# A change to a kernel

A Trainium2 kernel in raw Bass. Each change is traced through the code before it is run; then its result is given, and at the end why.

## The inputs

From the reference program:

~~~python
kernel_name = 'mk_conv_attn_hybrid_d2_conv_nhwc256_r4_432037'
~~~

The reference program's inputs, by name, type and shape:

~~~text
x: float32 [4, 16, 16, 64]
L0_conv_offset_w: float32 [3, 3, 64, 27]
L0_conv_offset_b: float32 [1, 1, 1, 27]
L0_conv_dcn_weight: float32 [64, 64, 3, 3]
L1_attn_w_qkv: float32 [768, 64]
L1_attn_w_out: float32 [64, 256]
L1_attn_b_out: float32 [64]
L1_attn_w1: float32 [256, 64]
L1_attn_wv: float32 [256, 64]
L1_attn_w2: float32 [64, 256]
L1_attn_ln1_g: float32 [64]
L1_attn_ln1_b: float32 [64]
L1_attn_ln2_g: float32 [64]
L1_attn_ln2_b: float32 [64]
L1_ffn_U_i: float32 [64, 64]
L1_ffn_V_i: float32 [64, 64]
L1_ffn_b_i: float32 [64]
L1_ffn_U_f: float32 [64, 64]
L1_ffn_V_f: float32 [64, 64]
L1_ffn_b_f: float32 [64]
L1_ffn_U_c: float32 [64, 64]
L1_ffn_V_c: float32 [64, 64]
L1_ffn_b_c: float32 [64]
L1_ffn_U_o: float32 [64, 64]
L1_ffn_V_o: float32 [64, 64]
L1_ffn_b_o: float32 [64]
~~~

## The kernel

This version passes the check below. Parts that the changes do not touch are left out, as marked.

~~~python
from contextlib import ExitStack
import numpy as np
import concourse.bass as bass
from concourse import mybir
F32 = mybir.dt.float32
BF16 = mybir.dt.bfloat16
ALU = mybir.AluOpType
ACT = mybir.ActivationFunctionType
AX = mybir.AxisListType
P = 128
B, SIDE, C = 4, 16, 64
N = SIDE * SIDE
TAPS = 9
OFFS = 3 * TAPS
OFFS2 = 2 * OFFS
ZC = TAPS * C // 2
HALVES = N // P
NHEADS, HD = 8, 32
HG = NHEADS * HD // P
HPG = NHEADS // HG
DFF = 256
FT = DFF // P
TT = 32
NT = N // TT
STEPS = TT
HC = C // 2
RING = 2 * STEPS
HATS_AT = 3
BATCH = 3
TOKENS_AT = (4, 7, 10)
CHANNELS_AT = (5, 8, 11)
KEYS_AT = (4, 7, 10)
VALUES_AT = (6, 9)
SLOTS = 2 * BATCH
TURNS = 3
SOON = 2
UNIT_RING = 4
FIRST = -9
EXP_SHIFT = 20.0
HEADS = (11, 19)
FIRST_TILE_FROM = 18
RESIDUALS = 16
PROJECT = 18
SUMMED = 21
WIDEN = 20
GELU = 20
PROJECTED = 19
GATED = 22
PRODUCT = 23
NARROW = 24
NARROWED = 26
STATS = (21, 26, 28)
AGGR = (22, 26, 29)
CENTRED = (24, 27)
SCALED = (25, 28, 30)
CELL_INPUT = 30
CELL_READY = 31
LEAD = 32
OUT_LAG = 2
GN_EPS = LN_EPS = 1e-5
COLS_LOAD = 4608
COLS_GROUPS = 4096
NS_STEP = 780
NS_FILL = 54
MOST = 3 * 512
COLS_EARLY = 512
NS_SCORES, NS_TURN, NS_WEIGH, NS_QUERIES = 570, 300, 320, 580
NS_PROJECT, NS_WIDEN, NS_NARROW, NS_INPUT, NS_PRELOAD, NS_STATES = 430, 545, 420, 140, 600, 210
K_ID, K_PAIR = 0, P
K_BASE = K_PAIR + P
K_GRID = K_BASE + HALVES * TAPS * 2
K_MASK = K_GRID + SIDE
K_END = K_MASK
CW_OW, CW_OB = 0, TAPS * OFFS2
CW_END = CW_OB + 1
AW_QKV, AW_OUT, AW_W1, AW_WV = 0, 768, 768 + HG * C, 768 + HG * C + DFF
AW_W2 = AW_WV + DFF
AW_BO = AW_W2 + FT * C
AW_END = AW_BO + 1
LW_V, LW_U, LW_END = 0, 3 * C, 6 * C
VEC_BO, VEC_G1, VEC_B1, VEC_G2, VEC_B2 = range(5)
def hybrid_kernel(nc, x_fm2, x_fm, conv_w, dcn_w, attn_w, lstm_w, vecs, consts, out):
    ctx = ExitStack()
    with ctx:
        def sb(name, shape, dt=F32):
            return ctx.enter_context(nc.sbuf_tensor(name, shape, dt))
        def bank(name):
            return ctx.enter_context(nc.psum_tensor(name, [P, 512], F32))
        def sem(name):
            return ctx.enter_context(nc.semaphore(name))
        X2 = sb("X2", [P, 2, N])
        X = sb("X", [C, B, N])
        CW = sb("CW", [P, CW_END])
        DW = sb("DW", [P, 2, TAPS * C])
        AW = sb("AW", [P, AW_END])
        LW = sb("LW", [C + 1, LW_END])
        VEC = sb("VEC", [P, 5, C])
        K = sb("K", [P, K_END])
# ... lines 99 to 102 left out
        OW = CW[:, CW_OW:CW_OB].rearrange("p (t o) -> p t o", t=TAPS)
        OB = CW[0:OFFS2, CW_OB:CW_OB + 1]
# ... lines 105 to 110 left out
        XN = sb("XN", [P, 2, SIDE + 2, SIDE + 2])
        XC = sb("XC", [P, 2, N])
        OM = sb("OM", [OFFS2, 2, N])
        POS = sb("POS", [P, 2, B, TAPS, HALVES])
        MK = sb("MK", [P, B, TAPS, HALVES])
        HAT = sb("HAT", [P, 2, B, TAPS, HALVES, SIDE])
        A = sb("A", [P, SLOTS, HALVES, N])
        AT = sb("AT", [P, SLOTS, 2, HALVES, P])
        Z = sb("Z", [P, 2, B, TAPS, C])
# ... lines 120 to 125 left out
        YT = sb("YT", [P, B, HALVES, 2, C])
        Y = sb("Y", [P, NT, C])
        YB = sb("YB", [P, NT, C])
        TB = sb("TB", [P, NT, C])
        YF = sb("YF", [P, B, N])
        KF = sb("KF", [P, HG, B, N])
        V = sb("V", [P, B, HALVES, NHEADS * HD])
        QS = sb("QS", [P, HG, B, TT])
        nmax = sb("nmax", [P, UNIT_RING])
        rinv = sb("rinv", [P, UNIT_RING])
        E = sb("E", [P, UNIT_RING, N])
        ET = sb("ET", [P, 2, HALVES, P])
        O = sb("O", [P, HG, TT, B])
        AY = sb("AY", [P, P])
# ... lines 140 to 142 left out
        GE = sb("GE", [P, FT, P])
        FF = sb("FF", [P, FT, P])
        st = sb("st", [P, 3, 9])
        mv = sb("mv", [P, 3, 2])
        rs = sb("rs", [P, 3, 1])
        half_neg = sb("half_neg", [P, NT])
        T1 = sb("T1", [P, NT, C])
        LN3 = sb("LN3", [P, C])
        XT = sb("XT", [C + 1, NT, TT, B])
        VW = sb("VW", [P, 3, C])
        UW = sb("UW", [C + 1, 3, C])
        H = sb("H", [P, RING, B])
        SU = sb("SU", [C, B, 3])
        TO = sb("TO", [C, B])
        OUT = sb("OUT", [P, 2, C])
        FB = sb("FB", [P, 512], BF16)
        banks = [bank(f"bank{i}") for i in range(8)]
        b_misc, b_om, b_omt = banks[0], banks[1], banks[2]
        b_z = banks[3:8] + banks[0:1]
        b_at = banks[1:3] + banks[0:1]
        b_cv = banks[4:6]
        b_x, b_y, b_k = banks[3], banks[6], banks[7]
        b_c0, b_c1, b_cs, b_s0, b_s1, b_et, b_pv, b_t = banks
        b_cell = [b_c0, b_c1]
        b_s = [b_s0, b_s1]
        b_s_first = [b_s1, b_c1, b_et, b_s1, b_c1, b_s0, b_pv, b_t]
        b_et_first, b_pv_first, b_pv_last = b_cs, b_c0, b_et
        CS = b_cs[C:P, 0:3 * B].rearrange("p (b q) -> p b q", q=3)
        TC = b_cs[C:P, 3 * B:4 * B]
        GT = b_cs[0:C, 0:3 * B].rearrange("p (b q) -> p b q", q=3)
        ld_x, ld_x1, ld_cw, ld_dw, ld_aw, ld_lw, ld_k, ld_v, zeroed, fb_zero, cs_zero = (sem(n) for n in (
            "ld_x", "ld_x1", "ld_cw", "ld_dw", "ld_aw", "ld_lw", "ld_k", "ld_v", "zeroed", "fb_zero", "cs_zero"))
        eps_set = sem("eps_set")
        v_link = sem("v_link")
        gn_sent, gn_avg, gn_var, gn_rs, xn_done, xc_done = (sem(n) for n in (
            "gn_sent", "gn_avg", "gn_var", "gn_rs", "xn_done", "xc_done"))
        om_mm, om_low, om_sb, omt_done, mask_act, dist, hat_abs, hat_act = (sem(n) for n in (
            "om_mm", "om_low", "om_sb", "omt_done", "mask_act", "dist", "hat_abs", "hat_act"))
        z_mm, z_sb, a_done, at_mm, at_sb, cv_mm, t0f_done = (sem(n) for n in (
# ... lines 182 to 194 left out
        st_done = sem("st_done")
        lw_done, ig_mm, o_mm, gates, o_gate, u_done, cell, tanh_c, h_done = (sem(n) for n in (
            "lw_done", "ig_mm", "o_mm", "gates", "o_gate", "u_done", "cell", "tanh_c", "h_done"))
        out_mm, out_add, stored = (sem(n) for n in ("out_mm", "out_add", "stored"))
        block = ctx.enter_context(nc.Block())
        GROUPS = [(b, k) for b in range(B) for k in range(TAPS)]
        UNITS = [(hg, b) for hg in range(HG) for b in range(B)]
        NU = len(UNITS)
        LAST = NT * STEPS
        def start(m):
            return m * STEPS - LEAD
        def at(g):
            return [(m, g - start(m)) for m in range(NT) if (FIRST if m else FIRST_TILE_FROM) <= g - start(m) < LEAD]
        def leaving(g):
            m, o = divmod(g - OUT_LAG, STEPS)
            return m - 1 if o == 0 and 1 <= m <= NT else None
        SCORES_AT = [-3] + [2 * u - 1 for u in range(1, NU)]
        EXP_AT = [2 * u for u in range(NU)]
        SUM_AT = [2 * u + 1 for u in range(NU)]
        TURN_AT = [2 * u + 2 for u in range(NU)]
        TURNED_AT = [2 * u + 3 for u in range(NU)]
        WEIGH_AT = [2 * u + 4 for u in range(NU)]
        def queries_at(m):
            return -6 if m == 1 else -9
        EVERY = range(start(0) + FIRST_TILE_FROM, LAST + OUT_LAG + 2)
        def unit(m, u):
            return UNITS[u] if m else (u % HG, u // HG)
        def score_bank(m, u):
            return b_s[u % 2] if m else b_s_first[u]
        def turned_bank(m, u):
            return (b_et if m else b_s1 if u in (5, 7) else b_et_first)[:, 0:N]
        def sum_of(m, u):
            return score_bank(m, u)[:, N:N + 1]
        def normalised_on_pool(n):
            return n if n <= NU - 2 else max(NU, n) - 2
        def queries_ready(m):
            return B + m
        def gate_out(m, gate, rows, cols):
            half, place = ((0, 0), (0, P), (C, 0))[gate]
            return b_cell[m % 2][half + rows.start:half + rows.stop, place + cols.start:place + cols.stop]
        @block.sync
        def _(sp):
            sp.dma_start(X2[:], x_fm2).then_inc(ld_x, 16)
            sp.dma_start(CW[:], conv_w).then_inc(ld_cw, 16)
            sp.dma_start(DW[:], dcn_w).then_inc(ld_dw, 16)
            sp.dma_start(AW[:], attn_w).then_inc(ld_aw, 16)
            sp.dma_start(VEC[:], vecs.rearrange("(o v) c -> o v c", o=1).to_broadcast([P, 5, C])).then_inc(ld_v, 16)
            for b in range(B):
                sp.wait_ge(t0_sb, b + 1)
                for q in range(P // TT):
                    sp.dma_start(T0[b:P:B, q::P // TT, :], T0T[TT * q:TT * (q + 1), b, :, :]).then_inc(t0_moved, 16)
                sp.wait_ge(y_done, b + 1)
                for q in range(P // TT):
                    sp.dma_start(Y[b:P:B, q::P // TT, :], YT[TT * q:TT * (q + 1), b, :, 0, :]).then_inc(y_moved, 16)
            for m in range(NT):
                sp.wait_ge(out_add, m + 1)
                if m >= 1:
                    sp.wait_ge(stored, 16 * m)
                sp.dma_start(out[m], OUT[:, m % 2, :]).then_inc(stored, 16)
            sp.wait_ge(stored, NT * 16)
        @block.gpsimd
        def _(pool):
            nc.gpsimd.memset(XN[:], 0.0).then_inc(zeroed, 1)
            nc.gpsimd.memset(half_neg[:], -0.5).then_inc(zeroed, 1)
            nc.gpsimd.memset(H[:], 0.0).then_inc(zeroed, 1)
            nc.gpsimd.memset(VW[:], 0.0).then_inc(zeroed, 1)
            nc.gpsimd.memset(XT[:], 1.0).then_inc(zeroed, 1)
            nc.gpsimd.memset(SU[:], 1.0).then_inc(zeroed, 1)
            nc.gpsimd.memset(AY[:], 0.0).then_inc(zeroed, 1)
            pool.wait_ge(zeroed, 7)
            pool.wait_ge(gn_var, 1)
            nc.gpsimd.tensor_tensor(grs[:, :, 0], gvar[:, :, 0], half_neg[:, 0:2], ALU.pow).then_inc(gn_rs, 1)
            pool.wait_ge(ld_lw, 16)
            for g, s in ((0, 0.5), (1, 1.0), (2, 0.5)):
                nc.gpsimd.tensor_scalar(VW[0:C, g, :], LW[0:C, LW_V + C * g:LW_V + C * (g + 1)], 0.5 * s, None,
                                        ALU.mult).then_inc(lw_done, 1)
                nc.gpsimd.tensor_scalar(UW[:, g, :], LW[:, LW_U + C * g:LW_U + C * (g + 1)], s, None,
                                        ALU.mult).then_inc(lw_done, 1)
            def first_root(b):
                pool.wait_ge(ln0_mv, b + 1)
                nc.gpsimd.tensor_tensor(rs0[:, b, :], mv0[:, b, :, 1], half_neg[:, 0:HALVES], ALU.pow).then_inc(ln0_rs, 1)
            def residuals(m):
                if m == 0:
                    pool.wait_ge(ld_v, 16)
                    pool.wait_ge(y_moved, 16 * B * P // TT)
                nc.gpsimd.tensor_tensor(YB[:, m, :], Y[:, m, :], VEC[:, VEC_BO, :], ALU.add).then_inc(yb_done, 1)
                if m == 0:
                    pool.wait_ge(t0_moved, 16 * B * P // TT)
                nc.gpsimd.tensor_tensor(TB[:, m, :], T0[:, m, :], VEC[:, VEC_B2, :], ALU.add).then_inc(yb_done, 1)
            def inverse_root(m, j):
                i = 3 * m + j + 1
                pool.wait_ge(t_mv, i)
                nc.gpsimd.tensor_tensor(rs[:, j, :], mv[:, j, 1:2], half_neg[:, 0:1], ALU.pow).then_inc(t_rs, 1)
            def normalised(m, u):
                i = NU * m + u
                pool.wait_ge(e_inv, i + 1)
                r = i % UNIT_RING
                nc.gpsimd.tensor_scalar(E[:, r, :], E[:, r, :], rinv[:, r:r + 1], 1.0, ALU.mult, ALU.mult
                                        ).then_inc(e_norm, 1)
            for b in range(B):
                first_root(b)
            for u in range(NU - 2):
                normalised(0, u)
            residuals(0)
            for g in EVERY:
                for m, o in at(g):
                    if m > 0 and o == RESIDUALS:
                        residuals(m)
                    if m > 0 and o in SUM_AT:
                        normalised(m, SUM_AT.index(o))
                    if o in AGGR:
                        inverse_root(m, AGGR.index(o))
        @block.tensor
        def _(pe):
            def fill(cols, idle):
                while cols >= 128:
                    n = min(cols, 512)
                    nc.tensor.matmul(idle[:, 0:n], FB[:, 0:P], FB[:, 0:n], start=True, stop=True)
                    cols -= n
            pe.wait_ge(fb_zero, 1)
            fill(COLS_LOAD, banks[7])
            pe.wait_ge(ld_k, 16)
            pe.wait_ge(gn_sent, 2)
            nc.tensor.matmul(b_misc[:, 0:4], pair, gme[:].rearrange("p j s -> p (j s)"),
                             start=True, stop=True).then_inc(gn_avg, 1)
            fill(COLS_GROUPS, banks[7])
            pe.wait_ge(ld_cw, 16)
            pe.wait_ge(xn_done, 2)
            for t in range(TAPS):
                dy, dx = t // 3, t % 3
                r = slice(C * (t % 2), C * (t % 2) + OFFS2)
                mm = nc.tensor.matmul(b_om[r, :].rearrange("p (j y x) -> p j y x", j=2, y=SIDE), OW[:, t, :],
                                      XN[:, :, dy:dy + SIDE, dx:dx + SIDE], start=(t < 2), stop=(t >= TAPS - 2))
            mm.then_inc(om_mm, 1)
            def z(i):
                b, pt = divmod(i, 2)
                if i >= 3:
                    pe.wait_ge(z_sb, 2 * (i - 2))
                for m in range(2):
                    nc.tensor.matmul(b_z[2 * (i % 3) + m][:, 0:ZC],
                                     XC[:, b // 2, P * pt:P * (pt + 1)], DW[:, b % 2, ZC * m:ZC * (m + 1)],
                                     start=True, stop=True).then_inc(z_mm, 1)
            pe.wait_ge(ld_dw, 16)
            pe.wait_ge(xc_done, 2)
            z(0)
            for i in range(4):
                j, h = divmod(i, 2)
                if h == 0:
                    pe.wait_ge(om_sb, j + 1)
                mm = nc.tensor.transpose(b_omt[:, OFFS2 * i:OFFS2 * (i + 1)], OM[:, j, P * h:P * (h + 1)],
                                         ident[0:OFFS2, 0:OFFS2])
            mm.then_inc(omt_done, 1)
# ... lines 347 to 362 left out
            def gather(g):
                b, k = GROUPS[g]
                pe.wait_ge(at_sb, g + 1)
                if k == 0 and b >= 2:
                    pe.wait_ge(t0f_done, 2 * (b - 1))
                for pt in range(2):
                    mm = nc.tensor.matmul(b_cv[b % 2][C * pt:C * (pt + 1), 0:N], Z[:, pt, b, k, :],
                                          AT[:, g % SLOTS, pt, :, :], start=(k == 0), stop=(k == TAPS - 1))
                mm.then_inc(cv_mm, 1)
# ... lines 372 to 380 left out
            def channels(b):
                pe.wait_ge(y_done, b + 1)
                for h in range(HALVES):
                    mm = nc.tensor.transpose(b_x[:, P * h:P * (h + 1)], YT[:, b, h, :, :].rearrange("p d c -> p (d c)"),
                                             ident)
                mm.then_inc(yt_mm, 1)
            def keys_queries(b):
# ... lines 388 to 393 left out
                for hg in range(HG):
                    r = slice(C * hg, C * (hg + 1))
                    nc.tensor.matmul((b_y, b_k)[hg][:, 0:N], AW[r, AW_QKV + 256 + P * hg:AW_QKV + 256 + P * (hg + 1)],
                                     YF[r, b, :], start=True, stop=True).then_inc(k_mm, 1)
                for hg in range(HG):
                    if b == B - 1:
# ... lines 400 to 406 left out
            def values(b):
                pe.wait_ge(k_sb, 2 * (b + 1))
                pe.wait_ge(q_done, b + 1)
                for h in range(HALVES):
                    r = slice(C * h, C * (h + 1))
                    mm = nc.tensor.matmul((b_y, b_k)[h][:, 0:256], YF[r, b, P * h:P * (h + 1)],
                                          AW[r, AW_QKV + 512:AW_QKV + 768], start=True, stop=True)
                mm.then_inc(v_mm, 1)
            def queries(m):
                pe.wait_ge(et_sb, NU * m)
                pe.wait_ge(r_done, 2 * m - 1)
                for hg in range(HG):
                    mm = nc.tensor.matmul(b_et[:, P * hg:P * (hg + 1)], AW[0:C, AW_QKV + P * hg:AW_QKV + P * (hg + 1)],
                                          YF[0:C, :, TT * m:TT * (m + 1)], start=True, stop=True)
                mm.then_inc(q_mm, 1)
# ... lines 422 to 542 left out
            def project(m, hg):
                pe.wait_ge(o_done, HG * m + hg + 1)
                mm = nc.tensor.matmul(b_et[:, 0:C], O[:, hg, :, :].rearrange("p t b -> p (t b)"),
                                      AW[:, AW_OUT + C * hg:AW_OUT + C * (hg + 1)], start=(hg == 0), stop=(hg == HG - 1),
                                      skip_group_check=True)
                if hg == HG - 1:
                    mm.then_inc(y_mm, 1)
            def widen(m, part):
                dst = (b_t, b_pv)[part]
                pe.wait_ge(ay_done, m + 1)
                for j in range(FT):
                    w = AW_W1 + P * (FT * part + j)
                    mm = nc.tensor.matmul(dst[:, P * j:P * (j + 1)], AW[:, w:w + P], AY[:], start=True, stop=True)
                mm.then_inc(h_mm, 1)
            def narrow(m):
                pe.wait_ge(ff_done, m + 1)
                for j in range(FT):
                    mm = nc.tensor.matmul(b_t[:, 0:C], FF[:, j, :], AW[:, AW_W2 + C * j:AW_W2 + C * (j + 1)],
                                          start=(j == 0), stop=(j == FT - 1))
                mm.then_inc(ff_mm, 1)
            def turn_input(m):
                pe.wait_ge(ln3_done, m + 1)
                nc.tensor.transpose(b_t[0:C, 0:P], LN3[:], ident).then_inc(xt_mm, 1)
            def turn_states(m):
                pe.wait_ge(h_done, STEPS * (m + 1))
                pe.wait_ge(xt_done, min(m + 2, NT))
                r = slice(STEPS * (m % 2), STEPS * (m % 2) + STEPS)
                nc.tensor.transpose(b_t[:, 0:C], H[0:C, r, :].rearrange("p s b -> p (s b)"), ident[0:C, 0:C]
                                    ).then_inc(out_mm, 1)
            def preloaded(m, gate, steps, start):
                return nc.tensor.matmul(gate_out(m, gate, slice(0, C), slice(B * steps.start, B * steps.stop)),
                                        UW[:, gate, :], XT[:, m, steps, :].rearrange("p s b -> p (s b)"), start=start,
                                        stop=True, skip_group_check=True)
            def preload(m):
                pe.wait_ge(xt_done, m + 1)
                if m >= 2:
                    pe.wait_ge(gates, STEPS * (m - 1))
                    pe.wait_ge(o_gate, STEPS * (m - 1))
                else:
                    pe.wait_ge(lw_done, 6)
                    pe.wait_ge(zeroed, 7)
                for gate in range(3):
                    mm = preloaded(m, gate, slice(0, SOON if m == 0 else STEPS), gate != 1)
                    if m == 0 and gate:
                        mm.then_inc((ig_mm, o_mm)[gate - 1], 1)
            def preload_rest():
                pe.wait_ge(gates, 1)
                for gate in range(3):
                    if gate == 2:
                        pe.wait_ge(o_gate, 1)
                    preloaded(0, gate, slice(SOON, STEPS), False)
            def planned(g):
                ns = 0
                for m, o in at(g):
                    ns += NS_QUERIES * (o == queries_at(m)) + NS_SCORES * (o in SCORES_AT) + NS_WEIGH * (o in WEIGH_AT)
                    ns += NS_TURN * (o in TURN_AT) + NS_PROJECT * (o in (PROJECT, PROJECT + 1)) + NS_PROJECT // 2 * (o == PROJECT + 2)
                    ns += NS_WIDEN * (o in (WIDEN, WIDEN + 1)) + NS_NARROW * (o == NARROW)
                    ns += NS_INPUT * (o == CELL_INPUT) + NS_PRELOAD * (o == CELL_READY)
                return ns + NS_STATES * (leaving(g) is not None)
            def beside(g):
                for m, o in at(g):
                    if o == CELL_INPUT:
                        turn_input(m)
                    if o == CELL_READY:
                        preload(m)
                    if o == queries_at(m):
                        queries(m)
                    if m > 0 and o in SCORES_AT:
                        scores(m, SCORES_AT.index(o))
                    if m > 0 and o in WEIGH_AT:
                        weigh(m, WEIGH_AT.index(o))
                    if m > 0 and o in TURN_AT:
                        turn_probs(m, TURN_AT.index(o))
                    if o == PROJECT:
                        project_turned(m, 0)
                        (project_turned if m == 0 else project)(m, 1 if m == 0 else 0)
                    if o == PROJECT + 1:
                        (project if m == 0 else project_turned)(m, 0 if m == 0 else 1)
                    if o == PROJECT + 2:
                        project(m, 1)
                    if o == WIDEN:
                        widen(m, 0)
                    if o == WIDEN + 1:
                        widen(m, 1)
                    if o == NARROW:
                        narrow(m)
                if leaving(g) is not None:
                    turn_states(leaving(g))
            def gate_sums(m, s, gate):
                for r in (slice(0, HC), slice(HC, C)):
                    mm = nc.tensor.matmul(gate_out(m, gate, r, slice(B * s, B * (s + 1))), VW[0:C, gate, r],
                                          H[0:C, (STEPS * m + s - 1) % RING, :], start=False, stop=True,
                                          skip_group_check=True)
                return mm
            for g in EVERY:
                if 0 <= g < LAST:
                    m, s = divmod(g, STEPS)
                    if g >= 1:
                        pe.wait_ge(h_done, g)
                        gate_sums(m, s, 0)
                        gate_sums(m, s, 1).then_inc(ig_mm, 1)
                    else:
                        preload_rest()
                    idle = b_cell[(m + 1) % 2]
                    cols = min(P * ((NS_STEP - planned(g)) // NS_FILL), MOST)
                    if g == LAST - 1:
                        cols = 0
                    if g >= 1:
                        gate_sums(m, s, 2).then_inc(o_mm, 1)
                    fill(cols, idle)
                elif start(0) + PROJECT + 2 < g < start(0) + CELL_INPUT:
                    fill(COLS_EARLY if g < start(0) + NARROWED or g == start(0) + CELL_INPUT - 1 else MOST, b_cell[1])
                beside(g)
        @block.scalar
        def _(act):
            act.dma_start(K[:], consts).then_inc(ld_k, 16)
            act.dma_start(X[:], x_fm).then_inc(ld_x1, 16)
            act.dma_start(LW[:], lstm_w).then_inc(ld_lw, 16)
            nc.scalar.preload_act_table(ACT.Sigmoid)
            act.wait_ge(gn_rs, 1)
            act.wait_ge(xn_done, 2)
# ... lines 664 to 666 left out
            def z_out(i):
                b, pt = divmod(i, 2)
                for m in range(2):
                    act.wait_ge(z_mm, 2 * i + m + 1)
                    nc.scalar.copy(Z[:, pt, b, :, :].rearrange("p k f -> p (k f)")[:, ZC * m:ZC * (m + 1)],
                                   b_z[2 * (i % 3) + m][:, 0:ZC]).then_inc(z_sb, 1)
# ... lines 673 to 678 left out
            for i in range(4):
                j, h = divmod(i, 2)
                src = b_omt[:, OFFS2 * i:OFFS2 * (i + 1)].rearrange("p (b o) -> p b o", b=2)[:, :, 18:27]
                nc.scalar.activation(MK[:, 2 * j:2 * j + 2, :, h], src, ACT.Tanh, scale=0.5).then_inc(mask_act, 1)
            def hats_abs(b):
                v = HAT[:, :, b, :, :, :].rearrange("p d k h v -> p d (k h v)")
                act.wait_ge(dist, b + 1)
                nc.scalar.activation(v, v, ACT.Abs).then_inc(hat_abs, 1)
            def hats_relu(b):
                v = HAT[:, :, b, :, :, :].rearrange("p d k h v -> p d (k h v)")
                act.wait_ge(hat_abs, b + 1)
                nc.scalar.activation(v, v, ACT.Relu, bias=1.0, scale=-1.0).then_inc(hat_act, 1)
            z_out(1)
            z_out(2)
# ... lines 693 to 696 left out
            def tokens_out(b):
                act.wait_ge(t0_mm, b + 1)
                act.wait_ge(ln0_st, b + 1)
                nc.scalar.copy(T0T[:, b, :, :].rearrange("p h c -> p (h c)"), b_x[:, 0:P]).then_inc(t0_sb, 1)
            def channels_out(b):
                act.wait_ge(yt_mm, b + 1)
                nc.scalar.copy(YF[:, b, :], b_x[:, 0:N]).then_inc(yf_done, 1)
            def keys_out(b):
                for hg in range(HG if b < B - 1 else 1):
                    act.wait_ge(k_mm, 2 * b + hg + 1)
                    if hg == 0 and b < B - 1:
                        act.wait_ge(q_done, b + 1)
                    nc.scalar.copy(KF[:, hg, b, :], (b_y, b_k)[hg][:, 0:N]).then_inc(k_sb, 1)
            def values_out(b):
                act.wait_ge(v_mm, b + 1)
                for h in range(HALVES if b < B - 2 else 1):
                    nc.scalar.copy(V[:, b, h, :], (b_y, b_k)[h][:, 0:256]).then_inc(v_sb, 1)
            def exponents(m, u):
                i = NU * m + u
                act.wait_ge(s_max, i + 1)
                if i >= UNIT_RING:
                    act.wait_ge(et_mm, i - UNIT_RING + 1)
                r = i % UNIT_RING
                nc.scalar.activation(E[:, r, :], score_bank(m, u)[:, 0:N], ACT.Sigmoid, bias=nmax[:, r:r + 1],
                                     accum_out=sum_of(m, u)).then_inc(e_done, 1)
            def turned(m, u):
                i = NU * m + u
                act.wait_ge(et_mm, i + 1)
                if i >= 2:
                    act.wait_ge(pv_mm, i - 1)
                nc.scalar.copy(ET[:, i % 2, :, :].rearrange("p h q -> p (h q)"), turned_bank(m, u)
                               ).then_inc(et_sb, 1)
# ... lines 729 to 766 left out
                turned(0, u)
            def queries_out(m):
                act.wait_ge(q_mm, B + m)
                act.wait_ge(s_mm, NU * m)
                nc.scalar.mul(QS[:].rearrange("p g b t -> p (g b t)"), b_et[:, 0:2 * P], HD ** -0.5).then_inc(q_done, 1)
            def gelu(m):
                act.wait_ge(h_mm, 2 * m + 1)
                ge = GE[:].rearrange("p j q -> p (j q)")
                nc.scalar.activation(ge, b_t[:, 0:FT * P], ACT.Erf, scale=2 ** -0.5).then_inc(ge_done, 1)
            act.wait_ge(zeroed, 7)
            for g in EVERY:
                if 0 <= g < LAST:
                    m, s = divmod(g, STEPS)
                    act.wait_ge(ig_mm, g + 1)
                    nc.scalar.activation(GT[:, :, 1:3].rearrange("p b g -> p g b"),
                                         b_cell[m % 2][0:C, 0:2 * P].rearrange("p (g s b) -> p g s b", g=2, b=B)[:, :, s, :],
                                         ACT.Tanh).then_inc(gates, 1)
                    act.wait_ge(o_mm, g + 1)
                    nc.scalar.activation(TO[:], gate_out(m, 2, slice(0, C), slice(B * s, B * (s + 1))), ACT.Tanh
                                         ).then_inc(o_gate, 1)
                    act.wait_ge(cell, g + 1)
                    nc.scalar.activation(TC, CS[:, :, 2], ACT.Tanh, scale=0.5).then_inc(tanh_c, 1)
                for m, o in at(g):
                    if m > 0 and o == queries_at(m) + 1:
                        queries_out(m)
                    if m > 0 and o in EXP_AT:
                        exponents(m, EXP_AT.index(o))
                    if m > 0 and o in TURNED_AT:
                        turned(m, TURNED_AT.index(o))
                    if o == PROJECTED:
                        act.wait_ge(yf_mm, m + 1)
# ... lines 798 to 802 left out
        def _(dve):
            def link(ins, n=[0]):
                n[0] += 1
                ins.then_inc(v_link, 1)
                dve.wait_ge(v_link, n[0])
            nc.vector.memset(FB[:], 0.0).then_inc(fb_zero, 1)
            for tile, added in ((gstat[:], N * GN_EPS), (st0[:].rearrange("p b h s -> p (b h) s"), C * LN_EPS),
                                (st[:], C * LN_EPS)):
# ... lines 811 to 818 left out
                ins = nc.vector.bn_aggr(gmv[:, j, :], gstat[:, j, :])
            link(ins)
            nc.vector.tensor_copy(gme[:, :, 0:1], gmv[:, :, 0:1]).then_inc(gn_sent, 1)
            link(nc.vector.tensor_tensor(gsq[:], gmv[:, :, 0:1], gmv[:, :, 0:1], ALU.mult))
            nc.vector.tensor_tensor(gme[:, :, 1:2], gsq[:], gmv[:, :, 1:2], ALU.add).then_inc(gn_sent, 1)
            dve.wait_ge(gn_avg, 1)
            link(nc.vector.tensor_copy(gmv[:].rearrange("p j s -> p (j s)"), b_misc[:, 0:4]))
            link(nc.vector.tensor_tensor(gsq[:], gmv[:, :, 0:1], gmv[:, :, 0:1], ALU.mult))
            nc.vector.tensor_tensor(gvar[:], gmv[:, :, 1:2], gsq[:], ALU.subtract).then_inc(gn_var, 1)
            dve.wait_ge(zeroed, 7)
            dve.wait_ge(gn_rs, 1)
            for j in range(2):
                nc.vector.tensor_scalar(XN[:, j, 1:SIDE + 1, 1:SIDE + 1],
                                        X2[:, j, :].rearrange("p (y x) -> p y x", y=SIDE),
                                        gmv[:, j, 0:1], grs[:, j, :], ALU.subtract, ALU.mult).then_inc(xn_done, 1)
            for j in range(2):
                dve.wait_ge(om_low, j + 1)
                nc.vector.tensor_tensor(OM[:, j, :], b_om[C:C + OFFS2, N * j:N * (j + 1)], OM[:, j, :], ALU.add
                                        ).then_inc(om_sb, 1)
# ... lines 838 to 848 left out
            pos = POS[:].rearrange("p d b k h -> p (d b k h)")
            nc.vector.tensor_scalar(MK[:], MK[:], 0.5, 0.5, ALU.mult, ALU.add)
            link(nc.vector.tensor_scalar(pos, pos, 0.0, float(SIDE + 1), ALU.max, ALU.min))
            def distances(b):
                kh = TAPS * HALVES
                p_b = POS[:, :, b, :, :].rearrange("p d k h -> p d (k h)")
                nc.vector.tensor_tensor(HAT[:, :, b, :, :, :].rearrange("p d k h v -> p d (k h) v"),
                                        p_b[:, :, :, None].to_broadcast([P, 2, kh, SIDE]),
                                        grid[:, None, None, :].to_broadcast([P, 2, kh, SIDE]),
                                        ALU.subtract).then_inc(dist, 1)
            def masked(b):
                dve.wait_ge(hat_act, b + 1)
                v = HAT[:, 0, b, :, :, :].rearrange("p k h v -> p (k h) v")
                m = MK[:, b, :, :].rearrange("p k h -> p (k h)")
                link(nc.vector.tensor_tensor(v, v, m[:, :, None].to_broadcast([P, TAPS * HALVES, SIDE]), ALU.mult))
# ... lines 864 to 880 left out
            def token_norm(b):
                dve.wait_ge(ln0_rs, b + 1)
                dve.wait_ge(t0_sb, b + 1)
                for h in range(HALVES):
                    ins = nc.vector.tensor_scalar(YT[:, b, h, :, :], T0T[:, b, h, None, :].to_broadcast([P, 2, C]),
                                                  mv0[:, b, h, 0:1], rs0[:, b, h:h + 1], ALU.subtract, ALU.mult)
                ins.then_inc(y_done, 1)
# ... lines 888 to 897 left out
            def last_keys():
                dve.wait_ge(k_mm, 2 * B)
                nc.vector.tensor_copy(KF[:, 1, B - 1, :], b_k[:, 0:N]).then_inc(k_sb, 1)
            def second_values(b):
                dve.wait_ge(v_mm, b + 1)
                nc.vector.tensor_copy(V[:, b, 1, :], b_k[:, 0:256]).then_inc(v_sb, 1)
            def largest(m, u):
                i = NU * m + u
                dve.wait_ge(s_mm, i + 1)
                r = i % UNIT_RING
                nc.vector.tensor_reduce(nmax[:, r:r + 1], score_bank(m, u)[:, 0:N], AX.X, ALU.max, negate=True
                                        ).then_inc(s_neg, 1)
            def shifted(m, u):
                i = NU * m + u
                dve.wait_ge(s_neg, i + 1)
                r = i % UNIT_RING
                nc.vector.tensor_scalar(nmax[:, r:r + 1], nmax[:, r:r + 1], EXP_SHIFT, None, ALU.subtract
                                        ).then_inc(s_max, 1)
            def inverse_sum(m, u):
                i = NU * m + u
                dve.wait_ge(e_done, i + 1)
                if i >= UNIT_RING:
                    dve.wait_ge(e_norm, normalised_on_pool(i - UNIT_RING + 1))
                r = i % UNIT_RING
                nc.vector.reciprocal(rinv[:, r:r + 1], sum_of(m, u)).then_inc(e_inv, 1)
            def normalised(u):
                dve.wait_ge(e_inv, u + 1)
                r = u % UNIT_RING
                nc.vector.tensor_scalar(E[:, r, :], E[:, r, :], rinv[:, r:r + 1], None, ALU.mult).then_inc(e_first, 1)
            distances(0)
            distances(1)
            for g, (b, k) in enumerate(GROUPS):
# ... lines 930 to 936 left out
                nc.vector.tensor_tensor(A[:, g % SLOTS, :, :].rearrange("p h (y x) -> p h y x", y=SIDE),
                                        HAT[:, 0, b, k, :, :, None].to_broadcast(sh),
                                        HAT[:, 1, b, k, :, None, :].to_broadcast(sh), ALU.mult).then_inc(a_done, 1)
                j, last = divmod(g, BATCH)
                if last == BATCH - 1 and j in TOKENS_AT:
# ... lines 942 to 948 left out
            def heads_early(hg):
                dve.wait_ge(pv_mm, NU - HG)
                nc.vector.tensor_copy(O[:, hg, :, 0:B - 1].rearrange("p t b -> p b t"),
                                      b_pv_first[:, P * hg:P * hg + TT * (B - 1)].rearrange("p (b t) -> p b t", b=B - 1)
                                      ).then_inc(o_early, 1)
            def heads_last():
                dve.wait_ge(pv_mm, NU)
                nc.vector.tensor_copy(O[:, :, :, B - 1], b_pv_last[:, 0:HG * P].rearrange("p (g b t) -> p g b t", g=HG, b=B)
                                      [:, :, B - 1, :]).then_inc(o_done, HG)
# ... lines 958 to 989 left out
            def heads_out(m, hg):
                dve.wait_ge(pv_mm, NU * m + B * (hg + 1))
                dve.wait_ge(y_mm, m)
                nc.vector.tensor_copy(O[:, hg, :, :].rearrange("p t b -> p b t"),
                                      b_pv[:, P * hg:P * (hg + 1)].rearrange("p (b t) -> p b t", b=B)).then_inc(o_done, 1)
            def norm_stats(m, j, src):
                nc.vector.bn_stats(st[:, j, 0:6], src).then_inc(st_done, 1)
            def norm_aggr(m, j):
                dve.wait_ge(st_done, 3 * m + j + 1)
                nc.vector.bn_aggr(mv[:, j, :], st[:, j, :]).then_inc(t_mv, 1)
            def norm_apply(m, j, dst, src):
                dve.wait_ge(t_rs, 3 * m + j + 1)
                return nc.vector.tensor_scalar(dst, src, mv[:, j, 0:1], rs[:, j, :], ALU.subtract, ALU.mult)
            def centre(m, j, r, gain):
                dve.wait_ge(t_mv, 3 * m + j + 1)
                nc.vector.scalar_tensor_tensor(out=r, in0=r, scalar=mv[:, j, 0:1], in1=VEC[:, gain, :],
                                               op0=ALU.subtract, op1=ALU.mult).then_inc(centred, 1)
            def scale(m, j, dst, r, bias):
                dve.wait_ge(centred, 2 * m + j + 1)
                dve.wait_ge(t_rs, 3 * m + j + 1)
                return nc.vector.scalar_tensor_tensor(out=dst, in0=r, scalar=rs[:, j, :], in1=bias,
                                                      op0=ALU.mult, op1=ALU.add)
            def beside_gates(g):
                for m, o in at(g):
                    if m == 0 and o == FIRST_TILE_FROM:
                        dve.wait_ge(et_sb, NU)
                        nc.vector.memset(CS, 0.0).then_inc(cs_zero, 1)
                        nc.vector.memset(GT[:, :, 0], 0.0).then_inc(cs_zero, 1)
                    if m > 0 and o in EXP_AT:
                        largest(m, EXP_AT.index(o))
                    if m > 0 and o in HEADS:
                        heads_out(m, HEADS.index(o))
                    if o == SUMMED:
                        dve.wait_ge(y_mm, m + 1)
                        dve.wait_ge(yb_done, 2 * m + 1)
                        nc.vector.tensor_tensor(R1[:], b_et[:, 0:C], YB[:, m, :], ALU.add).then_inc(r_done, 1)
                    if m == 0 and o == AGGR[0]:
                        norm_aggr(m, 0)
                    if o == GATED:
                        ge = GE[:].rearrange("p j q -> p (j q)")
                        dve.wait_ge(ge_done, m + 1)
                        nc.vector.scalar_tensor_tensor(out=ge, in0=ge, scalar=1.0, in1=b_t[:, 0:FT * P],
                                                       op0=ALU.add, op1=ALU.mult).then_inc(gated, 1)
                    if o == CENTRED[0]:
                        centre(m, 0, R1[:], VEC_G1)
                    if o == SCALED[0]:
                        scale(m, 0, X1[:], R1[:], VEC[:, VEC_B1, :]).then_inc(x1_done, 1)
                    if o == PRODUCT:
                        dve.wait_ge(gated, m + 1)
                        dve.wait_ge(h_mm, 2 * m + 2)
                        nc.vector.tensor_tensor(FF[:].rearrange("p j q -> p (j q)"), b_pv[:, 0:FT * P],
                                                GE[:].rearrange("p j q -> p (j q)"), ALU.mult).then_inc(ff_done, 1)
                    if o == NARROWED:
                        dve.wait_ge(ff_mm, m + 1)
                        dve.wait_ge(x1_done, m + 1)
                        nc.vector.scalar_tensor_tensor(out=R2[:], in0=b_t[:, 0:C], scalar=0.5, in1=X1[:],
                                                       op0=ALU.mult, op1=ALU.add).then_inc(r_done, 1)
                    if o == STATS[1]:
                        dve.wait_ge(r_done, 2 * m + 2)
                        norm_stats(m, 1, R2[:])
                    if o == CENTRED[1]:
                        centre(m, 1, R2[:], VEC_G2)
                    if o == SCALED[1]:
                        dve.wait_ge(yb_done, 2 * m + 2)
                        scale(m, 1, T1[:, m, :], R2[:], TB[:, m, :]).then_inc(t1_done, 1)
                    if o == AGGR[2]:
                        norm_aggr(m, 2)
                    if o == SCALED[2]:
                        norm_apply(m, 2, LN3[:], T1[:, m, :]).then_inc(ln3_done, 1)
                    if o == CELL_READY:
                        dve.wait_ge(xt_mm, m + 1)
                        nc.vector.tensor_copy(XT[0:C, m, :, :].rearrange("p t b -> p (t b)"), b_t[0:C, 0:P]
                                              ).then_inc(xt_done, 1)
                if leaving(g - 1) is not None:
                    m = leaving(g - 1)
                    dve.wait_ge(out_mm, m + 1)
                    if m >= 2:
                        dve.wait_ge(stored, 16 * (m - 1))
                    nc.vector.scalar_tensor_tensor(out=OUT[:, m % 2, :], in0=b_t[:, 0:C], scalar=0.5, in1=T1[:, m, :],
                                                   op0=ALU.mult, op1=ALU.add).then_inc(out_add, 1)
            def beside_tanh(g):
                for m, o in at(g):
                    if m > 0 and o in SUM_AT:
                        inverse_sum(m, SUM_AT.index(o))
                    if m > 0 and o in EXP_AT:
                        shifted(m, EXP_AT.index(o))
                    if o == STATS[0]:
                        dve.wait_ge(r_done, 2 * m + 1)
                        norm_stats(m, 0, R1[:])
                    if m > 0 and o == AGGR[0]:
                        norm_aggr(m, 0)
                    if o == STATS[2]:
                        dve.wait_ge(t1_done, m + 1)
                        norm_stats(m, 2, T1[:, m, :])
                    if o == AGGR[1]:
                        norm_aggr(m, 1)
            for g in EVERY:
                cell_step = 0 <= g < LAST
                if cell_step:
                    if g >= 1:
                        dve.wait_ge(h_done, g)
                    else:
                        dve.wait_ge(cs_zero, 2)
                    nc.vector.scalar_tensor_tensor(out=SU[:, :, 2], in0=H[0:C, (g - 1) % RING, :], scalar=0.5,
                                                   in1=CS[:, :, 2], op0=ALU.mult, op1=ALU.mult).then_inc(u_done, 1)
                beside_gates(g)
                if cell_step:
                    dve.wait_ge(gates, g + 1)
                    dve.wait_ge(u_done, g + 1)
                    nc.vector.tensor_tensor_scan(CS.rearrange("p b q -> p (b q)"),
                                                 GT.rearrange("p b q -> p (b q)"),
                                                 SU[:].rearrange("p b q -> p (b q)"), 0.0,
                                                 op0=ALU.mult, op1=ALU.add).then_inc(cell, 1)
                beside_tanh(g)
                if cell_step:
                    dve.wait_ge(tanh_c, g + 1)
                    dve.wait_ge(o_gate, g + 1)
                    if g % STEPS == 0 and g >= RING:
                        dve.wait_ge(out_mm, g // STEPS - 1)
                    nc.vector.scalar_tensor_tensor(out=H[0:C, g % RING, :], in0=TO[:], scalar=1.0, in1=TC,
                                                   op0=ALU.add, op1=ALU.mult).then_inc(h_done, 1)
def shape_constants():
    k = np.zeros((P, K_END), np.float32)
    p = np.arange(P)
    k[p, K_ID + p] = 1.0
    k[:, K_PAIR:K_PAIR + P] = np.where(p[:, None] // 2 == p[None, :] // 2, 0.5, 0.0)
    base = np.zeros((P, HALVES, TAPS, 2), np.float32)
    for h in range(HALVES):
# ... lines 1118 to 1121 left out
    k[:, K_GRID:K_GRID + SIDE] = np.arange(1, SIDE + 1)
    return k
def packed(i):
    f = {n: np.asarray(a) for n, a in i.items()}
# ... lines 1126 to 1133 left out
    for h in range(2):
        r = slice(C * h, C * (h + 1))
        cw[r, 0:CW_OB].reshape(C, TAPS, 2, OFFS)[:, :, h, :] = ow
        dcn[r, h] = dw
# ... lines 1138 to 1158 left out
def kernel(**inputs):
# ... lines 1160 to 1163 left out
    args = [nc.dram_tensor(f"in_{n}", a.shape, F32, kind="ExternalInput").ap() for n, a in arrays.items()]
    out = nc.dram_tensor("out_0_dram", (NT, P, C), F32, kind="ExternalOutput").ap()
# ... lines 1166 to 1170 left out
~~~

## The check

Each version is built for the chip and then run in the instruction-level simulator with its race detector on. The run must end, and the outputs must be finite and agree with the reference within bounds. A version can fail by a data race, a semaphore race, a deadlock, NaN or inf, wrong values, a read of memory that it has not written, or a refusal by the build. The simulator fills memory that was never written with NaN and refuses most reads of bytes that still belong to an earlier tile.

## Change 1, to the kernel above

~~~diff
--- before.py
+++ after.py
@@ -60,7 +60,7 @@
 GN_EPS = LN_EPS = 1e-5
 COLS_LOAD = 4608
 COLS_GROUPS = 4096
-NS_STEP = 780
+NS_STEP = 740
 NS_FILL = 54
 MOST = 3 * 512
 COLS_EARLY = 512
@@ -152,7 +152,8 @@
         VW = sb("VW", [P, 3, C])
         UW = sb("UW", [C + 1, 3, C])
         H = sb("H", [P, RING, B])
-        SU = sb("SU", [C, B, 3])
+        GT = sb("GT", [P, B, 4])
+        factors, addends = GT[0:C, :, :], GT[C:P, :, :]
         TO = sb("TO", [C, B])
         OUT = sb("OUT", [P, 2, C])
         FB = sb("FB", [P, 512], BF16)
@@ -163,13 +164,12 @@
         b_cv = banks[4:6]
         b_x, b_y, b_k = banks[3], banks[6], banks[7]
         b_c0, b_c1, b_cs, b_s0, b_s1, b_et, b_pv, b_t = banks
-        b_cell = [b_c0, b_c1]
+        b_ig, b_o = b_c0, b_c1
         b_s = [b_s0, b_s1]
         b_s_first = [b_s1, b_c1, b_et, b_s1, b_c1, b_s0, b_pv, b_t]
         b_et_first, b_pv_first, b_pv_last = b_cs, b_c0, b_et
-        CS = b_cs[C:P, 0:3 * B].rearrange("p (b q) -> p b q", q=3)
-        TC = b_cs[C:P, 3 * B:4 * B]
-        GT = b_cs[0:C, 0:3 * B].rearrange("p (b q) -> p b q", q=3)
+        CS = b_cs[C:P, 0:4 * B].rearrange("p (b q) -> p b q", q=4)
+        TC = b_cs[C:P, 4 * B:5 * B]
         ld_x, ld_x1, ld_cw, ld_dw, ld_aw, ld_lw, ld_k, ld_v, zeroed, fb_zero, cs_zero = (sem(n) for n in (
             "ld_x", "ld_x1", "ld_cw", "ld_dw", "ld_aw", "ld_lw", "ld_k", "ld_v", "zeroed", "fb_zero", "cs_zero"))
         eps_set = sem("eps_set")
@@ -229,9 +229,9 @@
             return n if n <= NU - 2 else max(NU, n) - 2
         def queries_ready(m):
             return B + m
-        def gate_out(m, gate, rows, cols):
-            half, place = ((0, 0), (0, P), (C, 0))[gate]
-            return b_cell[m % 2][half + rows.start:half + rows.stop, place + cols.start:place + cols.stop]
+        def gate_out(gate, rows, cols):
+            dst, half = ((b_ig, 0), (b_ig, C), (b_o, 0))[gate]
+            return dst[half + rows.start:half + rows.stop, cols]
         @block.sync
         def _(sp):
             sp.dma_start(X2[:], x_fm2).then_inc(ld_x, 16)
@@ -259,9 +259,10 @@
             nc.gpsimd.memset(H[:], 0.0).then_inc(zeroed, 1)
             nc.gpsimd.memset(VW[:], 0.0).then_inc(zeroed, 1)
             nc.gpsimd.memset(XT[:], 1.0).then_inc(zeroed, 1)
-            nc.gpsimd.memset(SU[:], 1.0).then_inc(zeroed, 1)
+            nc.gpsimd.memset(GT[:, :, 0], 0.0).then_inc(zeroed, 1)
+            nc.gpsimd.memset(factors[:, :, 3], 1.0).then_inc(zeroed, 1)
             nc.gpsimd.memset(AY[:], 0.0).then_inc(zeroed, 1)
-            pool.wait_ge(zeroed, 7)
+            pool.wait_ge(zeroed, 8)
             pool.wait_ge(gn_var, 1)
             nc.gpsimd.tensor_tensor(grs[:, :, 0], gvar[:, :, 0], half_neg[:, 0:2], ALU.pow).then_inc(gn_rs, 1)
             pool.wait_ge(ld_lw, 16)
@@ -306,10 +307,10 @@
                         inverse_root(m, AGGR.index(o))
         @block.tensor
         def _(pe):
-            def fill(cols, idle):
+            def fill(cols, idle, rows=slice(0, P)):
                 while cols >= 128:
                     n = min(cols, 512)
-                    nc.tensor.matmul(idle[:, 0:n], FB[:, 0:P], FB[:, 0:n], start=True, stop=True)
+                    nc.tensor.matmul(idle[rows, 0:n], FB[:, rows], FB[:, 0:n], start=True, stop=True)
                     cols -= n
             pe.wait_ge(fb_zero, 1)
             fill(COLS_LOAD, banks[7])
@@ -570,19 +571,20 @@
                 nc.tensor.transpose(b_t[:, 0:C], H[0:C, r, :].rearrange("p s b -> p (s b)"), ident[0:C, 0:C]
                                     ).then_inc(out_mm, 1)
             def preloaded(m, gate, steps, start):
-                return nc.tensor.matmul(gate_out(m, gate, slice(0, C), slice(B * steps.start, B * steps.stop)),
+                return nc.tensor.matmul(gate_out(gate, slice(0, C), slice(B * steps.start, B * steps.stop)),
                                         UW[:, gate, :], XT[:, m, steps, :].rearrange("p s b -> p (s b)"), start=start,
                                         stop=True, skip_group_check=True)
             def preload(m):
                 pe.wait_ge(xt_done, m + 1)
-                if m >= 2:
-                    pe.wait_ge(gates, STEPS * (m - 1))
-                    pe.wait_ge(o_gate, STEPS * (m - 1))
+                if m >= 1:
+                    pe.wait_ge(gates, STEPS * m)
                 else:
                     pe.wait_ge(lw_done, 6)
-                    pe.wait_ge(zeroed, 7)
+                    pe.wait_ge(zeroed, 8)
                 for gate in range(3):
-                    mm = preloaded(m, gate, slice(0, SOON if m == 0 else STEPS), gate != 1)
+                    if m >= 1 and gate == 2:
+                        pe.wait_ge(o_gate, STEPS * m)
+                    mm = preloaded(m, gate, slice(0, SOON if m == 0 else STEPS), True)
                     if m == 0 and gate:
                         mm.then_inc((ig_mm, o_mm)[gate - 1], 1)
             def preload_rest():
@@ -630,7 +632,7 @@
                     turn_states(leaving(g))
             def gate_sums(m, s, gate):
                 for r in (slice(0, HC), slice(HC, C)):
-                    mm = nc.tensor.matmul(gate_out(m, gate, r, slice(B * s, B * (s + 1))), VW[0:C, gate, r],
+                    mm = nc.tensor.matmul(gate_out(gate, r, slice(B * s, B * (s + 1))), VW[0:C, gate, r],
                                           H[0:C, (STEPS * m + s - 1) % RING, :], start=False, stop=True,
                                           skip_group_check=True)
                 return mm
@@ -643,15 +645,14 @@
                         gate_sums(m, s, 1).then_inc(ig_mm, 1)
                     else:
                         preload_rest()
-                    idle = b_cell[(m + 1) % 2]
                     cols = min(P * ((NS_STEP - planned(g)) // NS_FILL), MOST)
                     if g == LAST - 1:
                         cols = 0
                     if g >= 1:
                         gate_sums(m, s, 2).then_inc(o_mm, 1)
-                    fill(cols, idle)
+                    fill(cols, b_o, slice(C, P))
                 elif start(0) + PROJECT + 2 < g < start(0) + CELL_INPUT:
-                    fill(COLS_EARLY if g < start(0) + NARROWED or g == start(0) + CELL_INPUT - 1 else MOST, b_cell[1])
+                    fill(COLS_EARLY if g < start(0) + NARROWED or g == start(0) + CELL_INPUT - 1 else MOST, b_o)
                 beside(g)
         @block.scalar
         def _(act):
@@ -773,19 +774,19 @@
                 act.wait_ge(h_mm, 2 * m + 1)
                 ge = GE[:].rearrange("p j q -> p (j q)")
                 nc.scalar.activation(ge, b_t[:, 0:FT * P], ACT.Erf, scale=2 ** -0.5).then_inc(ge_done, 1)
-            act.wait_ge(zeroed, 7)
+            act.wait_ge(zeroed, 8)
             for g in EVERY:
                 if 0 <= g < LAST:
                     m, s = divmod(g, STEPS)
+                    act.wait_ge(u_done, g + 1)
                     act.wait_ge(ig_mm, g + 1)
-                    nc.scalar.activation(GT[:, :, 1:3].rearrange("p b g -> p g b"),
-                                         b_cell[m % 2][0:C, 0:2 * P].rearrange("p (g s b) -> p g s b", g=2, b=B)[:, :, s, :],
+                    nc.scalar.activation(GT[:, :, 1:3], b_ig[:, B * s:B * (s + 1), None].to_broadcast([P, B, 2]),
                                          ACT.Tanh).then_inc(gates, 1)
                     act.wait_ge(o_mm, g + 1)
-                    nc.scalar.activation(TO[:], gate_out(m, 2, slice(0, C), slice(B * s, B * (s + 1))), ACT.Tanh
+                    nc.scalar.activation(TO[:], gate_out(2, slice(0, C), slice(B * s, B * (s + 1))), ACT.Tanh
                                          ).then_inc(o_gate, 1)
                     act.wait_ge(cell, g + 1)
-                    nc.scalar.activation(TC, CS[:, :, 2], ACT.Tanh, scale=0.5).then_inc(tanh_c, 1)
+                    nc.scalar.activation(TC, CS[:, :, 3], ACT.Tanh, scale=0.5).then_inc(tanh_c, 1)
                 for m, o in at(g):
                     if m > 0 and o == queries_at(m) + 1:
                         queries_out(m)
@@ -825,7 +826,7 @@
             link(nc.vector.tensor_copy(gmv[:].rearrange("p j s -> p (j s)"), b_misc[:, 0:4]))
             link(nc.vector.tensor_tensor(gsq[:], gmv[:, :, 0:1], gmv[:, :, 0:1], ALU.mult))
             nc.vector.tensor_tensor(gvar[:], gmv[:, :, 1:2], gsq[:], ALU.subtract).then_inc(gn_var, 1)
-            dve.wait_ge(zeroed, 7)
+            dve.wait_ge(zeroed, 8)
             dve.wait_ge(gn_rs, 1)
             for j in range(2):
                 nc.vector.tensor_scalar(XN[:, j, 1:SIDE + 1, 1:SIDE + 1],
@@ -1014,7 +1015,6 @@
                     if m == 0 and o == FIRST_TILE_FROM:
                         dve.wait_ge(et_sb, NU)
                         nc.vector.memset(CS, 0.0).then_inc(cs_zero, 1)
-                        nc.vector.memset(GT[:, :, 0], 0.0).then_inc(cs_zero, 1)
                     if m > 0 and o in EXP_AT:
                         largest(m, EXP_AT.index(o))
                     if m > 0 and o in HEADS:
@@ -1089,17 +1089,18 @@
                     if g >= 1:
                         dve.wait_ge(h_done, g)
                     else:
-                        dve.wait_ge(cs_zero, 2)
-                    nc.vector.scalar_tensor_tensor(out=SU[:, :, 2], in0=H[0:C, (g - 1) % RING, :], scalar=0.5,
-                                                   in1=CS[:, :, 2], op0=ALU.mult, op1=ALU.mult).then_inc(u_done, 1)
+                        dve.wait_ge(cs_zero, 1)
+                    nc.vector.scalar_tensor_tensor(out=addends[:, :, 3], in0=H[0:C, (g - 1) % RING, :], scalar=0.5,
+                                                   in1=CS[:, :, 3], op0=ALU.mult, op1=ALU.mult).then_inc(u_done, 1)
                 beside_gates(g)
                 if cell_step:
                     dve.wait_ge(gates, g + 1)
                     dve.wait_ge(u_done, g + 1)
                     nc.vector.tensor_tensor_scan(CS.rearrange("p b q -> p (b q)"),
-                                                 GT.rearrange("p b q -> p (b q)"),
-                                                 SU[:].rearrange("p b q -> p (b q)"), 0.0,
+                                                 factors.rearrange("p b q -> p (b q)"),
+                                                 addends.rearrange("p b q -> p (b q)"), 0.0,
                                                  op0=ALU.mult, op1=ALU.add).then_inc(cell, 1)
+                    dve.wait_ge(cell, g + 1)
                 beside_tanh(g)
                 if cell_step:
                     dve.wait_ge(tanh_c, g + 1)
~~~

### Trace

1. The diff in order.
- `NS_STEP` 780 → 740 alters only how many filler columns PE issues.
- `SU` is removed. SBUF `GT` [128, 4, 4] arrives, with `factors` = partitions 0-63 and `addends` = partitions 64-127.
- `b_cell` becomes `b_ig` = bank 0 and `b_o` = bank 1. `CS` becomes `b_cs[64:128, 0:16]` and `TC` columns 16:20. The old PSUM `GT` goes.
- `gate_out` loses `m`: gate 0 is `b_ig` rows 0-63, gate 1 `b_ig` rows 64-127, gate 2 `b_o` rows 0-63.
- Pool memsets `GT[:, :, 0]` and `factors[:, :, 3]`. The `zeroed` waits shown go 7 → 8.
- `fill` takes rows. In the steps it writes `b_o` rows 64-127.
- `preload` waits on `gates`/`o_gate` at `STEPS * m`, and all three gates start a group.
- ACT waits on `u_done`, then does one Tanh over 128 partitions into `GT[:, :, 1:3]`. The cell tanh reads `CS[:, :, 3]`.
- DVE drops one memset (`cs_zero` 2 → 1), writes `addends[:, :, 3]`, scans `factors` with `addends`, and then waits on `cell`.

2. The `zeroed` total. The Pool memsets are XN, half_neg, H, VW, XT, GT column 0, factors column 3 and AY, which is 8. The waits shown ask for 8. `cs_zero` has one increment left and one wait of 1. Both counts agree.

3. Does the scan still compute the same cell? Before, factors were 0, tI, tG and addends 1, 1, u, giving 1, 1+tI, tG(1+tI)+u. Now factors are 0, tI, tI, 1 and addends 0, tG, tG, u. The states are 0, tG, tI·tG+tG, tG(1+tI)+u. The final value is the same and sits at q=3, which both the Tanh and the next `u` read. At q=0 the factor 0 resets the state for each b, and `CS` was memset finite. The values hold.

4. Who writes each GT byte first? Column 0 and `factors` column 3 come from Pool; ACT and DVE have both waited for `zeroed` 8. Columns 1:3 come from ACT, with `gates` g+1 before the scan. `addends` column 3 comes from DVE, with `u_done` g+1 before the scan. For reuse at g=1, ACT has already waited for `cell` 1 in step 0, and DVE has waited for `h_done` 1, which follows that scan. No GT race appears.

5. Do the gate banks survive the loss of double buffering? `preload(m)` runs at o=31, so g = 32m-1. For m=1 that is g=31: PE has issued the sums of step 31, ACT's gates for it make 32, and `preload` waits for `gates` 32 and then `o_gate` 32 before touching gate 2. At m=7, g=223 and the waits are 224. Every reader of the old tile's columns has finished.

6. Could those waits close a cycle? `gates` 32 needs `u_done` 32 and `ig_mm` 32. DVE issues that `u` before `beside_gates(31)`, and the PE sums precede `beside(31)`. DVE's XT copy needs `xt_mm`, issued at o=30. `o_gate` 32 needs `o_mm` 32, issued before the filler. There is no cycle.

7. Written-bits. Gate 0 with start=True clears bank 0 in quadrants 0-1, and gate 1 clears quadrants 2-3, so both may start; gate 2 clears quadrants 0-1 of bank 1. At m=0, `preload` covers columns 0:8 (SOON=2, B=4). `preload_rest` writes 8:128 with start=False onto clear bits and overwrites. Later sums add where bits are set. The filler's start=True on `b_o` rows 64-127 clears only quadrants 2-3. The Trainium skill's PSUM page gives the zero region as bank × written quadrants, so gate 2 keeps its bits.

8. Does the filler collide with ACT's read of gate 2? Same bank, but quadrants 2-3 against 0-1, which that page measured as clean. For gates 0 and 1, ACT reads all of bank 0 columns 4s:4s+4 after `ig_mm`, while PE's gate 2 sums and filler go on in bank 1. At g=0 `preload_rest` waits for `gates` 1 before bank 0 and `o_gate` 1 before bank 1. The next sums wait for `h_done`. The early full-row filler targets bank 1, as `b_cell[1]` was, and is followed on PE by the start=True preload. Closed.

9. Operands. ACT reads PSUM [128, 4, 2] with a zero step and writes fp32 SBUF. The filler has K=128, M=64 and its output at partition 64, with `FB[:, 64:128]` as stationary. The `u` instruction has `H` in SBUF at partition 0 and `CS` in PSUM at 64, so one SBUF tensor. Output `addends` is at partition 64.

10. The scan's inputs. Before, `GT` was in PSUM and `SU` in SBUF. Now `factors` is `GT[0:C, :, :]`, start partition 0, and `addends` is `GT[C:P, :, :]`, start partition 64. Both are SBUF, in quadrants 0 and 2. Does this hang? The new `dve.wait_ge(cell, g + 1)` follows at once, so no later Vector instruction is exposed. The hang is answered.

11. Does the wait also make the instruction acceptable? The Trainium skill's VectorE page states separately that the compiler back end compares the start partitions of the SBUF inputs of `tensor_tensor_scan`, among others, and refuses it with NCC_IBIR297 when they differ. A semaphore wait does not alter start partitions 0 and 64. This holds for all 256 scans, whatever the schedule. No printed line shows that check switched off, so a build omitting it remains the one doubt.

12. Left-out lines. `scores`, `weigh`, `turn_probs`, `project_turned` and `kernel` are partly unseen; a stale name there cannot be judged.

13. Weighing. Arithmetic, counts, written-bits, bank quadrants and the reuse waits all close. What remains is the scan with two SBUF inputs at partitions 0 and 64. It would be met at the build, before any run. The wait placed after it and the retuned `NS_STEP` suggest awareness of the hang, which leaves some chance that the build accepts it. The forecast is a refusal by the build.

Verdict before the run: the build refuses it (chance of passing: 35 in 100).

### Result

The version passed the check. It also gave the right result on a Trainium2 chip.

## Why change 1 passed

A near version was refused by the build:

~~~text
AssertionError: tensor_tensor_scan: data0 and data1 cannot both be in PSUM
  line 1164, in kernel: hybrid_kernel(nc, *args, out)
  line 801, in hybrid_kernel: @block.vector
  line 1099, in _: nc.vector.tensor_tensor_scan(CS, factors, addends, 0.0,
~~~

From that version to this one (the hunks that bear on the fault; 7 others are left out):

~~~diff
--- before.py
+++ after.py
@@ -153,4 +153,6 @@
         UW = sb("UW", [C + 1, 3, C])
         H = sb("H", [P, RING, B])
+        GT = sb("GT", [P, B, 4])
+        factors, addends = GT[0:C, :, :], GT[C:P, :, :]
         TO = sb("TO", [C, B])
         OUT = sb("OUT", [P, 2, C])
@@ -167,8 +169,6 @@
         b_s_first = [b_s1, b_c1, b_et, b_s1, b_c1, b_s0, b_pv, b_t]
         b_et_first, b_pv_first, b_pv_last = b_cs, b_c0, b_et
-        GT = b_cs[:, 0:9 * B].rearrange("p (b i j) -> p b i j", i=3, j=3)
-        factors, addends, update = GT[0:C, :, 0, :], GT[C:P, :, :, 1], GT[C:P, :, 2, 1]
-        CS = b_cs[C:P, 9 * B:12 * B].rearrange("p (b q) -> p b q", q=3)
-        TC = b_cs[C:P, 12 * B:13 * B]
+        CS = b_cs[C:P, 0:4 * B].rearrange("p (b q) -> p b q", q=4)
+        TC = b_cs[C:P, 4 * B:5 * B]
         ld_x, ld_x1, ld_cw, ld_dw, ld_aw, ld_lw, ld_k, ld_v, zeroed, fb_zero, cs_zero = (sem(n) for n in (
             "ld_x", "ld_x1", "ld_cw", "ld_dw", "ld_aw", "ld_lw", "ld_k", "ld_v", "zeroed", "fb_zero", "cs_zero"))
@@ -1090,13 +1090,16 @@
                         dve.wait_ge(h_done, g)
                     else:
-                        dve.wait_ge(cs_zero, 3)
-                    nc.vector.scalar_tensor_tensor(out=update, in0=H[0:C, (g - 1) % RING, :], scalar=0.5,
-                                                   in1=CS[:, :, 2], op0=ALU.mult, op1=ALU.mult).then_inc(u_done, 1)
+                        dve.wait_ge(cs_zero, 1)
+                    nc.vector.scalar_tensor_tensor(out=addends[:, :, 3], in0=H[0:C, (g - 1) % RING, :], scalar=0.5,
+                                                   in1=CS[:, :, 3], op0=ALU.mult, op1=ALU.mult).then_inc(u_done, 1)
                 beside_gates(g)
                 if cell_step:
                     dve.wait_ge(gates, g + 1)
                     dve.wait_ge(u_done, g + 1)
-                    nc.vector.tensor_tensor_scan(CS, factors, addends, 0.0,
+                    nc.vector.tensor_tensor_scan(CS.rearrange("p b q -> p (b q)"),
+                                                 factors.rearrange("p b q -> p (b q)"),
+                                                 addends.rearrange("p b q -> p (b q)"), 0.0,
                                                  op0=ALU.mult, op1=ALU.add).then_inc(cell, 1)
+                    dve.wait_ge(cell, g + 1)
                 beside_tanh(g)
                 if cell_step:
~~~

The easiest place to break is the `tensor_tensor_scan`, whose two inputs became halves of one tile. The near version cut both from `b_cs`, and the build answered "data0 and data1 cannot both be in PSUM". That rule comes from the message; the Trainium skill's PSUM page likewise limits a VectorE instruction to one PSUM tensor input. Here `GT = sb("GT", [P, B, 4])` puts `factors` and `addends` in SBUF, so neither input is in PSUM. In the kernel before the change the pair was `GT` in PSUM and `SU` in SBUF, which also met the rule.

SBUF brings a second danger: the inputs start at partitions 0 and 64, in different quadrants. The skill's VectorE page says such an instruction can hang with a later, unwaited Vector instruction. `dve.wait_ge(cell, g + 1)` stands directly after the scan and closes that. No run of a version with both inputs in SBUF and without this wait is shown.

The same page says the compiler back end refuses unequal SBUF start partitions for this instruction with NCC_IBIR297. The result disagrees: this version was built, passed, and was right on a chip. Why the refusal did not arise is not shown.

The values hold because factors 0, tI, tI, 1 and addends 0, tG, tG, u end in tG(1+tI)+u at q=3, which `CS[:, :, 3]` reads.

The trace in hindsight. Step 11 went wrong. It expected the back end's NCC_IBIR297 comparison to act on `factors = GT[0:C, :, :]` and `addends = GT[C:P, :, :]`, left a build omitting it as the one doubt, and so forecast a refusal before any run. The page does state that rule, so the reading was faithful, but that this build applies it was not shown. The printed code held contrary evidence: `dve.wait_ge(cell, g + 1)`, added right after the scan, serves only a scan that gets built and must not hang. Step 13 noticed this and gave it too little weight. It is evidence, not proof that the build accepts the pair.

Step 10 reasoned correctly about the hang and noted that both inputs are in SBUF. It did not close the PSUM limit on input pairs, the rule the near version broke; "Both are SBUF" already satisfied it. The counts recheck: eight `zeroed` increments, one `cs_zero`, 256 scans, and waits of 32 at g=31 and 224 at g=223. Steps 5 to 8 on the reused gate banks stand.

To carry over. When the inputs of a `tensor_tensor_scan` move between memories, check that they are not both in PSUM; if both are in SBUF and start in different quadrants, look for a wait on the scan before the next Vector instruction. The start-partition comparison alone did not predict a refusal by this build.
